# A change to a kernel

A Trainium2 kernel in raw Bass. Each change is traced through the code before it is run; then its result is given, and at the end why.

## The inputs

From the reference program:

~~~python
kernel_name = 'mk_adaln_d1_jaxref_r4_e2a5cf'
~~~

The reference program's inputs, by name, type and shape:

~~~text
L0_attn_hidden_states: float32 [4, 1024, 256]
L0_attn_Wq: float32 [1024, 256]
L0_attn_Wk: float32 [1024, 256]
L0_attn_Wv: float32 [1024, 256]
L0_attn_Wa: float32 [16, 256]
L0_attn_ba: float32 [16]
L0_attn_Wb: float32 [16, 256]
L0_attn_bb: float32 [16]
L0_attn_conv_q_w: float32 [1024, 1, 4]
L0_attn_conv_q_b: float32 [1024]
L0_attn_conv_k_w: float32 [1024, 1, 4]
L0_attn_conv_k_b: float32 [1024]
L0_attn_conv_v_w: float32 [1024, 1, 4]
L0_attn_conv_v_b: float32 [1024]
L0_attn_Wg: float32 [1024, 256]
L0_attn_bg: float32 [1024]
L0_attn_Wo: float32 [256, 1024]
L0_ffn_router_w: float32 [8, 256]
L0_ffn_w1: float32 [8, 512, 256]
L0_ffn_b1: float32 [8, 512]
L0_ffn_w2: float32 [8, 256, 512]
L0_ffn_b2: float32 [8, 256]
L0_c: float32 [4, 256]
L0_wmod: float32 [256, 1536]
~~~

## The kernel

This version passes the check below. Parts that the changes do not touch are left out, as marked.

~~~python
from contextlib import ExitStack
import concourse.bass as bass
from concourse import mybir
ALU = mybir.AluOpType
ACT = mybir.ActivationFunctionType
F32 = mybir.dt.float32
AX_X = mybir.AxisListType.X
P = 128
B, T, D = 4, 1024, 256
H, DH = 16, 64
C = H * DH
E, F = 8, 512
DC = D // P
M = C // P
FC = F // P
NT = T // P
G = 512
GH = T // G
GT = G // P
CLIP = 5.0
LN_EPS = 1e-5
# ... lines 22 to 28 stand in the diff
        def ps_in(stack):
            return lambda name, shape: stack.enter_context(nc.psum_tensor(name, shape, F32))
        def sem(name):
            return top.enter_context(nc.semaphore(name))
        sb = sb_in(top)
# ... lines 34 to 42 stand in the diff
        fmax = sb("fmax", [P, 1])
        flag = top.enter_context(nc.sbuf_tensor("flag", [P, 1], mybir.dt.int32))
        with ExitStack() as st:
            la, bt = sb_in(st)("log_alpha", [P, B * NT, H]), sb_in(st)("beta_tok", [P, B * NT, H])
            gate_logs(nc, sem, wab, bab_row, hT, la, bt)
            delta_fast(nc, sem, ident, wqkv, convp, tri_d, mask_d, hT, la, bt, ab_s, y_s, fmax)
        judge(nc, sem, fmax, flag)
        clipped = nc.values_load(flag[0:1, 0:1], min_val=0, max_val=1)
        with nc.If(clipped > 0):
# ... lines 52 to 68 stand in the diff
        wm = st.enter_context(nc.sbuf_tensor("wmod_sb", [P, DC, 6 * D], F32))
        absg = st.enter_context(nc.sbuf_tensor("gate_size", [P, 2 * B * D], F32))
        sgn = st.enter_context(nc.sbuf_tensor("gate_sign", [P, 2 * B * D], F32))
        raw = st.enter_context(nc.sbuf_tensor("gate_raw", [P, 2 * B * D], F32))
        ones = st.enter_context(nc.sbuf_tensor("ones_row", [P, P], F32))
# ... lines 74 to 77 left out
        def _(sp):
            sp.dma_start(c_sb[:], cT).then_inc(s_load, 16)
            sp.dma_start(wm[:], wmod).then_inc(s_load, 16)
            sp.dma_start(ident[:], ident_d).then_inc(s_load, 16)
# ... lines 82 to 87 stand in the diff
            nc.scalar.activation(sc[:], c_sb[:], ACT.Silu).then_inc(s_silu, 1)
        @block.vector
        def _(dve):
            nc.vector.memset(ones[:], 1.0).then_inc(s_v, 1)
            dve.wait_ge(s_v, 1)
            dve.wait_ge(s_silu, 1)
# ... lines 94 to 97 left out
            dve.wait_ge(s_col, 1)
            nc.vector.tensor_copy(modT[:], pm[:]).then_inc(s_v, 1)
            dve.wait_ge(s_v, 2)
            for part in (CA, CB):
                nc.vector.tensor_scalar(modT[:, 2 * part:2 * part + 2, :], modT[:, 2 * part:2 * part + 2, :], 1.0, None,
                                        ALU.add).then_inc(s_v, 1)
            dve.wait_ge(s_row, 1)
            nc.vector.tensor_copy(raw[:], pg[:].rearrange("p a d -> p (a d)")).then_inc(s_v, 1)
            dve.wait_ge(s_v, 5)
            nc.vector.tensor_scalar(sgn[:], raw[:], 0.0, 2.0, ALU.is_ge, ALU.mult).then_inc(s_v, 1)
            nc.vector.tensor_scalar(absg[:], raw[:], -1.0, None, ALU.mult).then_inc(s_v, 1)
            dve.wait_ge(s_v, 7)
            nc.vector.tensor_tensor(absg[:], absg[:], raw[:], ALU.max).then_inc(s_v, 1)
            nc.vector.tensor_scalar(sgn[:], sgn[:], -1.0, None, ALU.add).then_inc(s_v, 1)
# ... lines 112 to 119 stand in the diff
            pe.wait_ge(s_load, 80)
            pe.wait_ge(s_silu, 1)
            for j in range(12):
# ... lines 123 to 125 left out
            last.then_inc(s_col, 1)
# ... lines 127 to 133 left out
            last.then_inc(s_row, 1)
def norm_first(nc, sem, x, ident, modT, hT):
    s_x, s_st, s_ag, s_sq = sem("x_loaded"), sem("x_stats"), sem("x_moments"), sem("x_root")
    s_rs, s_n, s_t, s_e = sem("x_rstd"), sem("x_normed"), sem("x_turned"), sem("x_kept")
    with ExitStack() as st:
# ... lines 139 to 151 left out
        def _(act):
            act.wait_ge(s_ag, B * NT + 1)
            nc.scalar.activation(sd[:], mv[:, :, 1], ACT.Sqrt, bias=eps[:, 0:1]).then_inc(s_sq, 1)
        @block.vector
        def _(dve):
            nc.vector.memset(eps[:], LN_EPS).then_inc(s_ag, 1)
            dve.wait_ge(s_x, 16 * B)
            with dve.Fori(0, B * NT) as i:
                nc.vector.bn_stats(stats[:, bass.ds(i, 1), :], xs[:, bass.ds(i, 1), :]).then_inc(s_st, 1)
# ... lines 161 to 166 left out
            with dve.Fori(0, B * NT) as i:
                nc.vector.tensor_scalar(xs[:, bass.ds(i, 1), :], xs[:, bass.ds(i, 1), :], mv[:, bass.ds(i, 1), 0],
                                        rstd[:, bass.ds(i, 1)], ALU.subtract, ALU.mult).then_inc(s_n, 1)
# ... lines 170 to 188 left out
def gate_scalars(nc, sem, wab, bab, hT, ab_s):
    s_w, s_p, s_a, s_o = sem("ab_weights"), sem("ab_product"), sem("ab_sigmoid"), sem("ab_stored")
    with ExitStack() as st:
        w = st.enter_context(nc.sbuf_tensor("wab_sb", [P, DC, 2 * H], F32))
        bias = st.enter_context(nc.sbuf_tensor("bab_sb", [2 * H, 1], F32))
# ... lines 194 to 220 left out
def gate_logs(nc, sem, wab, bab_row, hT, la, bt):
    s_w, s_p, s_z, s_a, s_m = (sem("gl_weights"), sem("gl_product"), sem("gl_logits"), sem("gl_act"),
                               sem("gl_mins"))
    N = B * NT
    with ExitStack() as st:
        w = st.enter_context(nc.sbuf_tensor("gl_w", [P, DC, 2 * H], F32))
        bias = st.enter_context(nc.sbuf_tensor("gl_bias", [P, 2 * H], F32))
# ... lines 228 to 244 left out
        def _(dve):
            dve.wait_ge(s_w, 32)
            dve.wait_ge(s_p, 1)
            brow = bias[:].rearrange("p (a h) -> p a h", a=1).broadcast_to([P, N // 2, 2 * H])
            for i in range(2):
                nc.vector.tensor_tensor(z[:, i * N // 2:(i + 1) * N // 2, :], pz[:, i * N // 2:(i + 1) * N // 2, :],
                                        brow, ALU.add).then_inc(s_z, 1)
# ... lines 252 to 258 left out
        def _(act):
            act.wait_ge(s_z, 2)
            nc.scalar.activation(bt[:], z[:, :, H:2 * H], ACT.Sigmoid).then_inc(s_a, 1)
            nc.scalar.activation(az[:], z[:, :, 0:H], ACT.Abs).then_inc(s_a, 1)
            act.wait_ge(s_a, 2)
            nc.scalar.activation(az[:], az[:], ACT.Exp, scale=-1.0).then_inc(s_a, 1)
            act.wait_ge(s_a, 3)
            nc.scalar.activation(az[:], az[:], ACT.Ln, bias=1.0).then_inc(s_a, 1)
TRI64, TRI32, AFTER64, CHUNK0, CHUNK1 = range(5)
CH = 64
HB = 32
NCH = T // CH
NN = 2 * NT * 2
NG_K = 4
LIMIT = 4.99
def delta_fast(nc, sem, ident, wqkv, convp, tri_d, mask_d, hT, la, bt, ab_s, y_s, fmax):
    (s_turn, s_c, s_w, s_ar) = (sem("d_turn"), sem("d_const"), sem("d_weights"), sem("d_alpha_rows"))
    (s_proj, s_raw, s_tap, s_tp, s_silu) = (sem("d_proj"), sem("d_raw"), sem("d_taps"), sem("d_tap_part"),
# ... lines 277 to 283 left out
    (s_kk, s_T, s_kq, s_AT) = (sem("d_kk"), sem("d_T"), sem("d_kq"), sem("d_AT"))
    (s_x0, s_tq, s_sub, s_xt) = (sem("d_x_one"), sem("d_T_turned"), sem("d_subst"), sem("d_X_turned"))
    (s_p1, s_p1e, s_p2, s_p2e) = (sem("d_join1"), sem("d_join1_kept"), sem("d_join2"), sem("d_join2_kept"))
    (s_yk, s_yke, s_g, s_q) = (sem("d_yk"), sem("d_yk_kept"), sem("d_gamma_rows"), sem("d_q_decayed"))
    (s_U, s_Ue, s_S, s_Se, s_y, s_ye) = (sem("d_u"), sem("d_u_kept"), sem("d_s"), sem("d_s_kept"), sem("d_y"),
                                         sem("d_y_kept"))
# ... lines 290 to 296 stand in the diff
            return st.enter_context(nc.sbuf_tensor("d_" + name, [P, *shape], F32))
        tri = sb("tri", 5, P)
        msk = sb("msk", 2 * HB + CH)
# ... lines 300 to 310 stand in the diff
        R = [sb("R0", NN, DH), sb("R1", NN, DH)]
        KG = [sb("KG0", NN, DH), sb("KG1", NN, DH)]
        QA = [sb("QA0", NN, CH), sb("QA1", NN, CH)]
        ksq = KG[0]
        Lm_t = R[0]
# ... lines 316 to 329 stand in the diff
        zero = sb("zero", CH)
        msc = tap
        fm = sb("fm", 8)
        fone = sb("fone", 1)
        ps = st.enter_context(nc.psum_tensor("d_ps", [P, 8, G], F32))
        SA_, SB_, SC_, SD_ = ps[:, 0:2], ps[:, 2:4], ps[:, 4:6], ps[:, 6:8]
        def nview(pair, width):
            return pair.rearrange("p a (n c) -> p (a n) c", c=width)
        half = [slice(0, CH), slice(CH, P)]
# ... lines 339 to 342 left out
        def tile_heads(buf, rows, t8):
            return buf[rows].rearrange("p (b t h) c -> p b t (h c)", b=2, h=2)[:, :, t8, :]
        def wide(ap, n, width):
            return ap.rearrange("p (n a) -> p n a", a=1).broadcast_to([ap.shape[0], n, width])
        def mwide(ap, n):
# ... lines 348 to 365 stand in the diff
                                     ab_s[2 * m + h, 2 * bp + b2:2 * bp + b2 + 1, :].broadcast_to([DH, T])
                                     ).then_inc(s_ar, 16)
                sp.wait_ge(s_ye, 4 * (su + 1))
                for b2 in range(2):
                    sp.dma_start(y_s[2 * bp + b2, m], yT[:, b2, :]).then_inc(s_o, 16)
                sp.wait_ge(s_o, 32 * (su + 1))
                sp.wait_ge(s_end, su + 1)
# ... lines 373 to 396 stand in the diff
                                         ACT.Identity).then_inc(s_ktok, 1)
                act.wait_ge(s_sm, su + 1)
                nc.scalar.activation(ex4[:].rearrange("p a n -> p (a n)"), ps[:, 0, 0:4 * NN],
                                     ACT.Exp).then_inc(s_ex, 1)
                for i, (dst, pair) in enumerate(((Ed, SB_), (Eo, SC_))):
                    act.wait_ge(s_pd, su * 4 + (i + 1))
                    nc.scalar.activation(dst[:], nview(pair, HB), ACT.Exp).then_inc(s_ex, 1)
                for b2, pair in enumerate((SD_, SA_)):
                    act.wait_ge(s_pd, su * 4 + (b2 + 3))
                    for cp in range(2):
                        last = nc.scalar.activation(QA[cp][half[cp], b2 * 16:(b2 + 1) * 16, :],
                                                    nview(pair, CH)[half[cp]], ACT.Exp)
# ... lines 409 to 414 stand in the diff
                        rows = slice(cp * CH, cp * CH + HB)
                        last = nc.scalar.activation(Pp[rows, b2 * 16:(b2 + 1) * 16, :], nview(pair, HB)[rows, 0:16, :],
                                                    ACT.Identity)
                    last.then_inc(s_p1e, 1)
                for b2, pair in enumerate((SD_, SA_)):
                    act.wait_ge(s_p2, su * 2 + (b2 + 1))
                    for cp in range(2):
                        rows = slice(cp * CH, cp * CH + HB)
                        last = nc.scalar.activation(L[cp][rows, b2 * 16:(b2 + 1) * 16, HB:CH],
                                                    nview(pair, HB)[rows, 16:32, :], ACT.Identity, scale=-1.0)
                    last.then_inc(s_p2e, 1)
                for b2, pair in enumerate((SB_, SC_)):
                    act.wait_ge(s_yk, su * 2 + (b2 + 1))
                    for cp in range(2):
# ... lines 429 to 445 stand in the diff
            def body(bp, m, su):
                count = pool.compute_val(su + 1)
                pool.wait_ge(s_c, 32)
                pool.wait_ge(s_turn, count)
                nc.gpsimd.memset(X[:], 0.0).then_inc(s_x0, 1)
                count = pool.compute_val(su * 2 + 1)
                pool.wait_ge(s_c, 32)
                pool.wait_ge(s_x0, count)
                nc.gpsimd.memset(X[:].rearrange("p r c -> p (r c)")[:, 0:HB * HB:HB + 1], 1.0).then_inc(s_x0, 1)
                pool.wait_ge(s_sel, su * 2 + 2)
                nc.gpsimd.tensor_tensor(Lm_d[:], wide(lsu[:], NN, HB), mwide(mask_d32, NN), ALU.mult)
                nc.gpsimd.tensor_tensor(Lm_o[:], wide(lsu[:], NN, HB), mwide(mask_o32, NN), ALU.mult)
                nc.gpsimd.tensor_tensor(Lm_t[:], wide(lsu[:], NN, CH), mwide(mask_t64, NN), ALU.mult).then_inc(s_lm, 1)
                pool.wait_ge(s_ktok, su * 2 + 2)
                nc.gpsimd.tensor_tensor(ksq[:], ktok[:], ktok[:], ALU.mult).then_inc(s_ksq, 1)
                pool.wait_ge(s_ex, su * 5 + 5)
                nc.gpsimd.tensor_tensor(Ed[:], Ed[:], mwide(mask_d32, NN), ALU.mult).then_inc(s_em, 1)
                for cp in range(2):
                    pool.wait_ge(s_em, su * 3 + (cp + 1))
                    nc.gpsimd.tensor_tensor(QA[cp][half[cp]], QA[cp][half[cp]], mwide(mask_t64, NN)[half[cp]],
                                            ALU.mult).then_inc(s_em, 1)
                pool.wait_ge(s_em, su * 3 + 3)
                pool.wait_ge(s_n2, su + 1)
                for cp in range(2):
                    if cp:
                        pool.wait_ge(s_y0, su * 5 + 2)
                    nc.gpsimd.tensor_tensor(KG[cp][half[cp]], ktok[half[cp]], wide(ex4[half[cp], 1, :], NN, DH),
                                            ALU.mult).then_inc(s_y0, 1)
                    pool.wait_ge(s_y0, su * 5 + (2 * cp + 1))
                    rows = half[1 - cp]
                    nc.gpsimd.tensor_tensor(KG[cp][rows], wide(ex4[rows, 2 + cp, :], NN, DH),
                                            mwide(ident[:, rows], NN)[rows], ALU.mult).then_inc(s_y0, 1)
# ... lines 478 to 484 stand in the diff
                        pool.wait_ge(s_zt, su * 2 * NG_K + 2 * (g - 1))
                    nc.gpsimd.tensor_tensor(Z[g % 2][:], Ua[:], wide(kmax[:, :, g], NN, DH), ALU.mult).then_inc(s_z, 1)
            turns(pool, body)
        @block.vector
        def _(dve):
            dve.wait_ge(s_c, 32)
            nc.vector.memset(raw[:, :, 0:4], 0.0).then_inc(s_mx, 1)
            nc.vector.memset(zero[:], 0.0).then_inc(s_mx, 1)
            nc.vector.memset(L[0][HB:CH, :, 0:HB], 0.0).then_inc(s_mx, 1)
# ... lines 494 to 516 stand in the diff
                dve.wait_ge(s_rt, su + 1)
                nc.vector.tensor_scalar(rn[:], rt[:], NORM_EPS, None, ALU.max).then_inc(s_sc, 1)
                dve.wait_ge(s_sc, su * 5 + 1)
                nc.vector.reciprocal(rn[:], rn[:]).then_inc(s_sc, 1)
# ... lines 521 to 529 left out
                nc.vector.tensor_tensor(Ed[:], Ed[:], wide(cc[:], NN, HB), ALU.mult).then_inc(s_ec, 1)
                nc.vector.tensor_tensor(Eo[:], Eo[:], wide(cc[:], NN, HB), ALU.mult).then_inc(s_ec, 1)
                dve.wait_ge(s_ec, su * 2 + 2)
                for b2, pair in enumerate((SD_, SA_)):
                    dve.wait_ge(s_kk, su * 2 + (b2 + 1))
                    ns = slice(b2 * 16, (b2 + 1) * 16)
                    for q4 in range(4):
                        rows = slice(q4 * HB, (q4 + 1) * HB)
                        c0 = (q4 % 2) * HB
                        ins = nc.vector.tensor_tensor(by_head(Td[rows, ns, :]), hview(pair)[rows, :, :, c0:c0 + HB],
                                                      by_head(Ed[rows, ns, :]), ALU.mult)
                        if q4 % 2:
                            ins = nc.vector.tensor_tensor(by_head(To[rows, ns, :]), hview(pair)[rows, :, :, 0:HB],
                                                          by_head(Eo[rows, ns, :]), ALU.mult)
                    ins.then_inc(s_T, 1)
                dve.wait_ge(s_T, su * 2 + 2)
                nc.vector.transpose(Tq[:], Td[:].rearrange("p n s -> p s n")).then_inc(s_tq, 1)
                dve.wait_ge(s_em, su * 3 + 3)
                for b2, pair in enumerate((SD_, SA_)):
                    dve.wait_ge(s_kq, su * 2 + (b2 + 1))
                    ns = slice(b2 * 16, (b2 + 1) * 16)
                    for cp in range(2):
                        a = by_head(QA[cp][half[cp], ns, :])
                        ins = nc.vector.tensor_tensor(a, hview(pair)[half[cp]], a, ALU.mult)
                    ins.then_inc(s_AT, 1)
# ... lines 555 to 573 left out
                nc.vector.transpose(Xn[:].rearrange("p n c -> p c n"),
                                    X[:].rearrange("p r c -> p c r")).then_inc(s_xt, 1)
                for b2, pair in enumerate((SB_, SC_)):
                    dve.wait_ge(s_vt, su * 2 + (b2 + 1))
                    ns = slice(b2 * 16, (b2 + 1) * 16)
                    for cp in range(2):
                        ins = nc.vector.tensor_tensor(R[cp][half[cp], ns, :], nview(pair, DH)[half[cp]],
                                                      wide(brn[half[cp], ns], 16, DH), ALU.mult)
# ... lines 582 to 588 stand in the diff
                                                           arow[:, b2, c * CH:(c + 1) * CH], zero[:], 1.0,
                                                           ALU.mult, ALU.add)
                ins.then_inc(s_g, 1)
                dve.wait_ge(s_g, su + 1)
                for cp in range(2):
                    for h in range(2):
                        for b2 in range(2):
                            ins = nc.vector.tensor_tensor(
                                QA[cp][half[1 - cp], b2 * 16 + h:(b2 + 1) * 16:2, :],
                                qT[half[h], b2, :].rearrange("p (t a c) -> p t a c", a=2, c=CH)[:, :, cp, :],
                                grow[half[h], b2, :].rearrange("p (t a c) -> p t a c", a=2, c=CH)[:, :, cp, :],
                                ALU.mult)
                ins.then_inc(s_q, 1)
                dve.wait_ge(s_ktok, su * 2 + 2)
# ... lines 603 to 608 stand in the diff
                    dve.wait_ge(s_U, su * NCH + (c + 1))
# ... lines 610 to 620 stand in the diff
                    dve.wait_ge(s_zt, su * 2 * NG_K + (i + 1))
                    if i >= 2:
                        dve.wait_ge(s_r, su * 2 * NG_K + (i - 1))
                    for hf in range(2):
                        hs = slice(hf * G, (hf + 1) * G)
                        nc.vector.tensor_tensor_scan(
                            msc[:, i % 2, hs], arow[:, b2, hs], pair[:, hf, :],
                            0.0 if hf == 0 else msc[:, i % 2, G - 1:G], ALU.mult, ALU.add).then_inc(s_m, 1)
                        dve.wait_ge(s_m, su * 4 * NG_K + (2 * i + hf + 1))
# ... lines 630 to 633 left out
                nc.vector.tensor_tensor(fmax[:], fmax[:], fone[:], ALU.max).then_inc(s_end, 1)
            turns(dve, body)
            dve.wait_ge(s_end, TURNS)
# ... lines 637 to 655 stand in the diff
                        last = nc.tensor.transpose(nview(pair, P)[:, t8, :], kT[:, b2, t8 * P:(t8 + 1) * P],
# ... lines 657 to 663 stand in the diff
                last.then_inc(s_sm, 1)
                for a in range(2):
                    last = nc.tensor.matmul(SB_[:, a, :], tri[:, TRI32, :],
                                            Lm_d[:].rearrange("p n c -> p (n c)")[:, a * G:(a + 1) * G],
# ... lines 668 to 683 left out
                for b2, pair in enumerate((SB_, SC_)):
                    pe.wait_ge(s_silu, su * 6 + (5 + b2))
# ... lines 686 to 690 left out
                for other, order, s_done in ((kT, (SD_, SA_), s_kk), (qT, (SD_, SA_), s_kq)):
                    for b2, pair in enumerate(order):
                        freed, kept = (s_ex, su * 5 + (4 + b2)) if other is kT else (s_T, su * 2 + (b2 + 1))
                        count = pe.compute_val(kept)
                        pe.wait_ge(s_c, 32)
                        pe.wait_ge(freed, count)
                        for t8 in range(NT):
                            for h in range(2):
                                for cp in range(2):
                                    c = 2 * t8 + cp
                                    hr, cr = slice(h * DH, (h + 1) * DH), slice(cp * CH, (cp + 1) * CH)
                                    last = nc.tensor.matmul(hview(pair)[cr, t8, h, :],
                                                            kT[hr, b2, c * CH:(c + 1) * CH],
# ... lines 704 to 714 stand in the diff
                            last = nc.tensor.matmul(nview((SD_, SA_)[b2], HB)[lo, n % 16, :], To[hi, n, :],
                                                    L[cp][hi, n, HB:CH], start=True, stop=True)
                    last.then_inc(s_p1, 1)
                for b2 in range(2):
                    count = pe.compute_val(su * 2 + (b2 + 1))
                    pe.wait_ge(s_c, 32)
                    pe.wait_ge(s_p1e, count)
# ... lines 722 to 727 left out
                for b2, pair in enumerate((SB_, SC_)):
                    count, count1, count2 = (pe.compute_val(su * 2 + (b2 + 1)), pe.compute_val(su * 5 + 5),
                                             pe.compute_val(su * 2 + (b2 + 1)))
                    pe.wait_ge(s_c, 32)
                    pe.wait_ge(s_p2e, count)
                    pe.wait_ge(s_y0, count1)
# ... lines 734 to 753 left out
                for c in range(NCH):
                    cp = c % 2
                    if c:
                        pe.wait_ge(s_Se, su * (NCH - 1) + c)
# ... lines 758 to 784 left out
def judge(nc, sem, fmax, flag):
    s_v, s_g = sem("j_vector"), sem("j_all")
# ... lines 787 to 803 left out
def project(nc, sem, wqkv, convp, ones2, hT, qkv_s):
    s_w, s_p, s_raw, s_tap = sem("p_weights"), sem("p_product"), sem("p_raw"), sem("p_taps")
    s_silu, s_sq, s_nn, s_rt = sem("p_silu"), sem("p_square"), sem("p_norm2"), sem("p_norm")
    s_k, s_o, s_z = sem("p_kn"), sem("p_stored"), sem("p_zero")
    s_r, s_tick, s_st = sem("p_recip"), sem("p_tick"), sem("p_unit_stored")
    with ExitStack() as st:
        w = st.enter_context(nc.sbuf_tensor("wqkv_sb", [P, 2, 3, DC, P], F32))
        cw = st.enter_context(nc.sbuf_tensor("convp_sb", [P, 2, 3, 5], F32))
        raw = st.enter_context(nc.sbuf_tensor("raw", [P, 4 + T], F32))
        tap = st.enter_context(nc.sbuf_tensor("tap", [P, T], F32))
        res = st.enter_context(nc.sbuf_tensor("res", [P, 3, T], F32))
# ... lines 815 to 817 left out
        pp = st.enter_context(nc.psum_tensor("pp", [P, 2, T], F32))
# ... lines 819 to 846 left out
        def _(act):
            with act.Fori(0, M) as m:
                act.wait_ge(s_w, m * 32 + 32)
                for b in range(B):
                    for n in range(3):
# ... lines 852 to 859 left out
                        nc.scalar.activation(tap[:], pp[:, u % 2, :], ACT.Identity, bias=cw[:, 0, n, 4:5],
                                             scale=cw[:, 0, n, 3:4]).then_inc(s_raw, 1)
# ... lines 862 to 872 left out
        def _(dve):
            nc.vector.memset(raw[:, 0:4], 0.0).then_inc(s_z, 1)
            with dve.Fori(0, M) as m:
                dve.wait_ge(s_w, m * 32 + 32)
                for b in range(B):
                    for n in range(3):
                        u = 3 * b + n
                        dve.wait_ge(s_raw, 1 + m * (6 * B) + (2 * u + 2))
                        for i, k in enumerate((2, 1, 0)):
                            ins = nc.vector.scalar_tensor_tensor(
# ... lines 883 to 932 left out
def scan(nc, sem, ones2, qkv_s, ab_s, y_s):
# ... lines 934 to 936 left out
    s_ab, s_in, s_d, s_y, s_o = sem("s_ab"), sem("s_in"), sem("s_step"), sem("s_y"), sem("s_out")
    with ExitStack() as st:
        al = st.enter_context(nc.sbuf_tensor("alpha", [P, T], F32))
        be = st.enter_context(nc.sbuf_tensor("beta", [P, T], F32))
        S = st.enter_context(nc.sbuf_tensor("state", [P, HI, DH], F32))
        W = st.enter_context(nc.sbuf_tensor("outer", [P, HI, DH], F32))
        r = st.enter_context(nc.sbuf_tensor("seen", [P, HI], F32))
        u = st.enter_context(nc.sbuf_tensor("update", [P, HI], F32))
# ... lines 945 to 953 left out
        def _(pool):
# ... lines 955 to 960 left out
            with pool.Fori(0, NBK) as n:
# ... lines 962 to 975 left out
                for half in range(2):
                    for b in range(B):
                        pr = slice(half * 64 + b * H, half * 64 + (b + 1) * H)
                        pool.dma_start(y_s[b].rearrange("m (a j) t -> (m a) j t", a=2)
                                     [:, half * HI:(half + 1) * HI, bass.ds(n * TB, TB)], yb[pr]).then_inc(s_o, 16)
                pool.wait_ge(s_o, n * 128 + 128)
                pool.wait_ge(s_tick, 1 + n * 3 + 2)
                nc.gpsimd.tensor_tensor(tick[:], ones2[:, 0:8], ones2[:, 0:8], ALU.add).then_inc(s_tick, 1)
                pool.wait_ge(s_tick, 1 + n * 3 + 3)
                nc.gpsimd.tensor_tensor(tick2[:], ones2[:, 0:8], ones2[:, 0:8], ALU.add).then_inc(s_st, 1)
        @block.vector
        def _(dve):
# ... lines 988 to 992 left out
            with dve.Fori(0, NBK) as n:
# ... lines 994 to 996 left out
                with dve.Fori(0, TB) as t:
# ... lines 998 to 1005 left out
                    nc.vector.tensor_reduce(r[:], W[:], AX_X, ALU.add).then_inc(s_d, 1)
# ... lines 1007 to 1016 left out
                    nc.vector.scalar_tensor_tensor(out=S[:].rearrange("p i j -> p (i j)"),
# ... lines 1018 to 1020 left out
                                                   op1=ALU.add).then_inc(s_d, 1)
                    dve.wait_ge(s_d, base + 6)
                    nc.vector.tensor_scalar(S[:], S[:], CLIP, -CLIP, ALU.min, ALU.max).then_inc(s_d, 1)
                    dve.wait_ge(s_d, base + 7)
                    nc.vector.tensor_tensor(W[:], S[:], q_row, ALU.mult).then_inc(s_d, 1)
                    dve.wait_ge(s_d, base + 8)
                    nc.vector.tensor_reduce(yb[:, :, bass.ds(t, 1)].rearrange("p i a -> p (i a)"), W[:], AX_X,
# ... lines 1028 to 1034 stand in the diff
    with ExitStack() as st:
        wg_sb = st.enter_context(nc.sbuf_tensor("wg_sb", [P, DC, C], F32))
        bg_sb = st.enter_context(nc.sbuf_tensor("bg_sb", [P, M], F32))
        wo_sb = st.enter_context(nc.sbuf_tensor("wo_sb", [P, M, D], F32))
        y = st.enter_context(nc.sbuf_tensor("y", [P, 2, M, G], F32))
# ... lines 1040 to 1044 left out
        NG = B * GH
        @block.sync
        def _(sp):
            sp.dma_start(wg_sb[:], wg).then_inc(s_w, 16)
# ... lines 1049 to 1054 stand in the diff
                sp.dma_start(y[:, g % 2], y_s[g // GH].rearrange("m p t -> p m t")
# ... lines 1056 to 1062 stand in the diff
                    act.wait_ge(s_m, i - 1)
                nc.scalar.activation(g_sb[:, i % 2, :], pg[:, i % 2, :], ACT.Silu,
# ... lines 1065 to 1071 stand in the diff
                    i = g * M + m
                    dve.wait_ge(s_g, i + 1)
                    nc.vector.tensor_tensor(y[:, g % 2, m, :], y[:, g % 2, m, :], g_sb[:, i % 2, :],
                                            ALU.mult).then_inc(s_m, 1)
                for j in range(GT):
# ... lines 1077 to 1080 left out
                    nc.vector.tensor_tensor(tmp[:, i % 2, :], po[:, i % 2, 0:D], gates[:, 0, g // GH, :],
                                            ALU.mult).then_inc(s_t, 1)
                    dve.wait_ge(s_t, i + 1)
                    nc.vector.tensor_tensor(x1[:, i, :], x1[:, i, :], tmp[:, i % 2, :], ALU.add).then_inc(s_x1, 1)
# ... lines 1085 to 1091 stand in the diff
                    if i >= 2:
                        pe.wait_ge(s_g, i - 1)
                    for dc in range(DC):
                        last = nc.tensor.matmul(pg[:, i % 2, :], wg_sb[:, dc, m * P:(m + 1) * P],
                                                hT[:, dc, g * G:(g + 1) * G], start=(dc == 0), stop=(dc == DC - 1))
                    last.then_inc(s_gp, 1)
                pe.wait_ge(s_m, M * (g + 1))
# ... lines 1099 to 1106 left out
def norm_second(nc, sem, ident, modT, rw_sb, b2, x1, h2T, comb, acc):
# ... lines 1108 to 1110 left out
    s_v, s_x, s_c, s_cc = sem("n_vector"), sem("n_exp"), sem("n_comb_turned"), sem("n_comb_kept")
# ... lines 1112 to 1235 left out
def experts(nc, sem, w1, b1, w2, h2T, comb, acc):
    s_w = [sem("e_weights_even"), sem("e_weights_odd")]
    s_h, s_g, s_y, s_a = sem("e_up"), sem("e_gelu"), sem("e_down"), sem("e_acc")
    with ExitStack() as st:
        w1_sb = st.enter_context(nc.sbuf_tensor("w1_sb", [P, 2, DC, F], F32))
        w2_sb = st.enter_context(nc.sbuf_tensor("w2_sb", [P, 2, FC, D], F32))
        b1_sb = st.enter_context(nc.sbuf_tensor("b1_sb", [P, 2, FC], F32))
        hm = st.enter_context(nc.sbuf_tensor("hm", [P, 2, FC, G], F32))
        ph = st.enter_context(nc.psum_tensor("ph", [P, 4, G], F32))
        py = st.enter_context(nc.psum_tensor("py", [P, 4, G], F32))
# ... lines 1246 to 1256 left out
        def _(act):
            with act.Fori(0, E // 2) as e2:
                for p in range(2):
                    act.wait_ge(s_w[p], e2 * 48 + 48)
                    for g in range(NG):
# ... lines 1262 to 1266 left out
                        for f in range(FC):
                            act.wait_ge(s_h, e2 * (2 * NG * FC) + (i * FC + f + 1))
                            nc.scalar.activation(hm[:, i % 2, f, :], ph[:, f % 4, :], ACT.Gelu,
                                                 bias=b1_sb[:, p, f:f + 1]).then_inc(s_g, 1)
# ... lines 1271 to 1313 left out
def finish(nc, sem, gates, x1, acc, out):
    s_m, s_a, s_o = sem("f_scaled"), sem("f_sum"), sem("f_stored")
    with ExitStack() as st:
# ... lines 1317 to 1324 left out
        def _(dve):
            for i in range(B * NT):
                nc.vector.tensor_tensor(acc[:, i, :], acc[:, i, :], gates[:, 1, i // NT, :], ALU.mult).then_inc(s_m, 1)
            for i in range(B * NT):
                dve.wait_ge(s_m, i + 1)
                nc.vector.tensor_tensor(acc[:, i, :], acc[:, i, :], x1[:, i, :], ALU.add).then_inc(s_a, 1)
def kernel(**inputs):
# ... lines 1332 to 1337 left out
    wqkv = np.stack([cols(a["attn_W" + n]).reshape(P, DC, M, P) for n in "qkv"])
    convp = np.stack([np.concatenate([a[f"attn_conv_{n}_w"].reshape(C, 4), a[f"attn_conv_{n}_b"].reshape(C, 1)], 1)
                      .reshape(M, P, 5) for n in "qkv"])
    ident = np.eye(P, dtype=np.float32)
    ones2 = np.kron(np.eye(2, dtype=np.float32), np.ones((DH, DH), np.float32))
# ... lines 1343 to 1372 left out
    feeds, args = {}, []
    for name, v in arrays.items():
        v = np.ascontiguousarray(v)
        feeds[name + "_in"] = v
        args.append(nc.dram_tensor(name + "_in", v.shape, F32, kind="ExternalInput").ap())
    args.append(nc.dram_tensor("out_0", (P, B * NT, D), F32, kind="ExternalOutput").ap())
# ... lines 1379 to 1384 stand in the diff
    return got.transpose(1, 0, 2).reshape(B, T, D)
~~~

## The check

Each version is built for the chip and then run in the instruction-level simulator with its race detector on. The run must end, and the outputs must be finite and agree with the reference within bounds. A version can fail by a data race, a semaphore race, a deadlock, NaN or inf, wrong values, a read of memory that it has not written, or a refusal by the build. The simulator fills memory that was never written with NaN and refuses most reads of bytes that still belong to an earlier tile.

## Change 1, to the kernel above

~~~diff
--- before.py
+++ after.py
@@ -22,7 +22,7 @@
 NORM_EPS = 1e-12
 SA, CA, GA, SB, CB, GB = range(6)
 def adaln_delta_moe(nc, x, cT, wmod, wqkv, convp, wg, bg, wab, bab, wo, rw, w1, b1, w2, b2,
-                    ident_d, ones2_d, tri_d, mask_d, bab_row, out, qkv_s, ab_s, y_s):
+                    ident_d, ones2_d, tri_d, mask_d, bab_row, out, qkv_s, ab_s, y_s, gates_s):
     with ExitStack() as top:
         def sb_in(stack):
             return lambda name, shape: stack.enter_context(nc.sbuf_tensor(name, shape, F32))
@@ -34,9 +34,8 @@
         ident = sb("ident", [P, P])
         ones2 = sb("ones2", [P, P])
         modT = sb("modT", [P, 12, B])
-        gates = sb("gates", [P, 2, B, D])
         rw_sb = sb("rw_sb", [P, DC, E])
-        modulation(nc, top, sem, cT, wmod, rw, ident_d, ones2_d, ident, ones2, modT, gates, rw_sb)
+        modulation(nc, sem, cT, wmod, rw, ident_d, ones2_d, ident, ones2, modT, gates_s, rw_sb)
         hT = sb("hT", [P, DC, B * T])
         norm_first(nc, sem, x, ident, modT, hT)
         gate_scalars(nc, sem, wab, bab, hT, ab_s)
@@ -52,17 +51,19 @@
             project(nc, sem, wqkv, convp, ones2, hT, qkv_s)
             scan(nc, sem, ones2, qkv_s, ab_s, y_s)
         x1 = sb("x1", [P, B * NT, D])
-        attn_out(nc, sem, x, y_s, wg, bg, wo, hT, gates, x1)
+        gates = sb("gates", [P, 2, B, D])
+        attn_out(nc, sem, x, y_s, wg, bg, wo, gates_s, hT, gates, x1)
         h2T = hT
         comb = sb("comb", [P, B * NT, E])
         acc = sb("acc", [P, B * NT, D])
         norm_second(nc, sem, ident, modT, rw_sb, b2, x1, h2T, comb, acc)
         experts(nc, sem, w1, b1, w2, h2T, comb, acc)
         finish(nc, sem, gates, x1, acc, out)
-def modulation(nc, top, sem, cT, wmod, rw, ident_d, ones2_d, ident, ones2, modT, gates, rw_sb):
+def modulation(nc, sem, cT, wmod, rw, ident_d, ones2_d, ident, ones2, modT, gates_s, rw_sb):
     s_load, s_silu, s_bc = sem("mod_loaded"), sem("mod_silu"), sem("mod_spread")
-    s_col, s_row, s_v = sem("mod_columns"), sem("mod_rows"), sem("mod_vector")
+    s_col, s_row, s_v, s_o = sem("mod_columns"), sem("mod_rows"), sem("mod_vector"), sem("mod_stored")
     with ExitStack() as st:
+        gates = st.enter_context(nc.sbuf_tensor("gates_made", [P, 2 * B * D], F32))
         c_sb = st.enter_context(nc.sbuf_tensor("c_sb", [P, DC, B], F32))
         sc = st.enter_context(nc.sbuf_tensor("silu_c", [P, DC, B], F32))
         scb = st.enter_context(nc.sbuf_tensor("silu_c_spread", [P, DC, B, P], F32))
@@ -82,6 +83,9 @@
             sp.dma_start(ones2[:], ones2_d).then_inc(s_load, 16)
             sp.dma_start(rw_sb[:], rw).then_inc(s_load, 16)
             sp.wait_ge(s_load, 80)
+            sp.wait_ge(s_v, 11)
+            sp.dma_start(gates_s, gates[0:1, :]).then_inc(s_o, 16)
+            sp.wait_ge(s_o, 16)
         @block.scalar
         def _(act):
             act.wait_ge(s_load, 80)
@@ -112,8 +116,7 @@
             dve.wait_ge(s_v, 9)
             nc.vector.tensor_scalar(absg[:], absg[:], 0.25, None, ALU.max).then_inc(s_v, 1)
             dve.wait_ge(s_v, 10)
-            nc.vector.tensor_tensor(gates[:].rearrange("p a b d -> p (a b d)"), absg[:], sgn[:],
-                                    ALU.mult).then_inc(s_v, 1)
+            nc.vector.tensor_tensor(gates[:], absg[:], sgn[:], ALU.mult).then_inc(s_v, 1)
             dve.wait_ge(s_v, 11)
         @block.tensor
         def _(pe):
@@ -290,7 +293,8 @@
     (s_ua, s_z, s_zt, s_m, s_r, s_end, s_o) = (sem("d_u_abs"), sem("d_z"), sem("d_z_turned"), sem("d_bound"),
                                                sem("d_bound_max"), sem("d_end"), sem("d_stored"))
     s_mx = sem("d_max")
-    TURNS = (B // 2) * M
+    BP = B // 2
+    TURNS = BP * M
     U6 = [(n, b2) for n in (1, 0, 2) for b2 in range(2)]
     with ExitStack() as st:
         def sb(name, *shape):
@@ -300,11 +304,10 @@
         mask_d32, mask_o32, mask_t64 = msk[:, 0:HB], msk[:, HB:2 * HB], msk[:, 2 * HB:]
         w = sb("w", 3, DC, P)
         cw = sb("cw", 3, 5)
-        raw = sb("raw", 2, 4 + T)
+        raw = sb("raw", 6, 4 + T)
         tap = sb("tap", 2, T)
         qT, kT, vT = sb("qT", 2, T), sb("kT", 2, T), sb("vT", 2, T)
         res = [qT, kT, vT]
-        yT = vT
         lsu, bsu = sb("lsu", NN), sb("bsu", NN)
         ktok = sb("ktok", NN, DH)
         L = [sb("L0", NN, CH), sb("L1", NN, CH)]
@@ -316,14 +319,17 @@
         Pp, Xn = sb("Pp", NN, HB), sb("Xn", NN, HB)
         Lm_d, Lm_o = Pp, Xn
         ex4 = sb("ex4", 4, NN)
-        Ed, Eo = sb("Ed", NN, HB), sb("Eo", NN, HB)
+        EX = sb("EX", 2, HB, HB)
+        Ed, X, Eo = EX[:, 0], EX[:, 1], sb("Eo", NN, HB)
+        Td, To = Ed, Eo
+        Tq = sb("Tq", HB, HB)
+        grow = EX[:].rearrange("p a n c -> p a (n c)")
+        yT = grow
         Y0 = tap[:].rearrange("p a (n c) -> p (a n) c", c=DH)
         Z = KG
         Ua = ktok
-        Td, To, Tq, X = sb("Td", NN, HB), sb("To", NN, HB), sb("Tq", HB, HB), sb("X", HB, HB)
         tmp = Td
         arow = sb("arow", 2, T)
-        grow = raw[:, :, 4:]
         n2, rt, rn, brn, cc, yc = (sb("n2", NN), sb("rt", NN), sb("rn", NN), sb("brn", NN), sb("cc", NN),
                                    sb("yc", NN))
         kmax = sb("kmax", NN, NG_K)
@@ -348,18 +354,21 @@
             return ap.rearrange("p (a c) -> p a c", a=1).broadcast_to([P, n, ap.shape[1]])
         block = st.enter_context(nc.Block())
         def turns(eng, body):
-            with eng.Fori(0, B // 2) as bp:
-                with eng.Fori(0, M) as m:
-                    body(bp, m, bp * M + m)
+            with eng.Fori(0, M) as m:
+                for bp in range(BP):
+                    body(bp, m, m * BP + bp)
         @block.sync
         def _(sp):
             sp.dma_start(tri[:], tri_d).then_inc(s_c, 16)
             sp.dma_start(msk[:], mask_d).then_inc(s_c, 16)
             sp.sem_inc(s_turn, 1)
+            sp.dma_start(w[:], wqkv[0]).then_inc(s_w, 16)
+            sp.dma_start(cw[:], convp[0]).then_inc(s_w, 16)
             for su in range(TURNS):
-                bp, m = su // M, su % M
-                sp.dma_start(w[:], wqkv[m]).then_inc(s_w, 16)
-                sp.dma_start(cw[:], convp[m]).then_inc(s_w, 16)
+                m, bp = su // BP, su % BP
+                if bp == BP - 1:
+                    sp.dma_start(w[:], wqkv[(m + 1) % M]).then_inc(s_w, 16)
+                    sp.dma_start(cw[:], convp[(m + 1) % M]).then_inc(s_w, 16)
                 for b2 in range(2):
                     for h in range(2):
                         sp.dma_start(arow[h * DH:(h + 1) * DH, b2, :],
@@ -373,24 +382,29 @@
                 sp.sem_inc(s_turn, 1)
         @block.scalar
         def _(act):
+            def keep(i, turn, pair):
+                act.wait_ge(s_proj, turn * 6 + (i + 1))
+                nc.scalar.activation(raw[:, i, 4:], pair.rearrange("p a c -> p (a c)"), ACT.Identity).then_inc(s_raw, 1)
+            def tap_first(i, turn):
+                act.wait_ge(s_raw, turn * 6 + (i + 1))
+                if i >= 2:
+                    act.wait_ge(s_silu, turn * 6 + (i - 1))
+                nc.scalar.activation(tap[:, i % 2, :], raw[:, i, 4:], ACT.Identity, bias=cw[:, U6[i][0], 4:5],
+                                     scale=cw[:, U6[i][0], 3:4]).then_inc(s_tap, 1)
+            def silu(i, turn):
+                act.wait_ge(s_tp, turn * 36 + 6 * (i + 1))
+                nc.scalar.activation(res[U6[i][0]][:, U6[i][1], :], tap[:, i % 2, :], ACT.Silu).then_inc(s_silu, 1)
+            act.wait_ge(s_w, 32)
+            for i in range(6):
+                keep(i, 0, (SD_, SA_)[i % 2])
+            for i in range(2):
+                tap_first(i, 0)
+            for i in range(6):
+                silu(i, 0)
+                if i < 4:
+                    tap_first(i + 2, 0)
             def body(bp, m, su):
                 act.wait_ge(s_turn, su + 1)
-                act.wait_ge(s_w, su * 32 + 32)
-                def silu(i):
-                    n, b2 = U6[i]
-                    act.wait_ge(s_tap, su * 6 + (i + 1))
-                    nc.scalar.activation(res[n][:, b2, :], tap[:, i % 2, :], ACT.Silu).then_inc(s_silu, 1)
-                for i, (n, b2) in enumerate(U6):
-                    act.wait_ge(s_proj, su * 6 + (i + 1))
-                    if i >= 2:
-                        act.wait_ge(s_silu, su * 6 + (i - 1))
-                    pp = (SA_, SB_)[i % 2].rearrange("p a c -> p (a c)")
-                    nc.scalar.activation(raw[:, i % 2, 4:], pp, ACT.Identity)
-                    nc.scalar.activation(tap[:, i % 2, :], pp, ACT.Identity, bias=cw[:, n, 4:5],
-                                         scale=cw[:, n, 3:4]).then_inc(s_raw, 1)
-                    if i >= 1:
-                        silu(i - 1)
-                silu(5)
                 for b2, pair in enumerate((SC_, SD_)):
                     act.wait_ge(s_kt, su * 2 + (b2 + 1))
                     nc.scalar.activation(ktok[:, b2 * 16:(b2 + 1) * 16, :], nview(pair, DH),
@@ -409,6 +423,8 @@
                     last.then_inc(s_ex, 1)
                 act.wait_ge(s_n2, su + 1)
                 nc.scalar.activation(rt[:], n2[:], ACT.Sqrt).then_inc(s_rt, 1)
+                for i in range(6):
+                    keep(i, su + 1, (SD_, SA_)[i % 2])
                 for b2, pair in enumerate((SD_, SA_)):
                     act.wait_ge(s_p1, su * 2 + (b2 + 1))
                     for cp in range(2):
@@ -429,17 +445,33 @@
                         last = nc.scalar.activation(L[cp][half[1 - cp], b2 * 16:(b2 + 1) * 16, :],
                                                     nview(pair, CH)[half[1 - cp]], ACT.Identity)
                     last.then_inc(s_yke, 1)
-                for hf in range(2):
+                def keep_y(hf):
                     act.wait_ge(s_y, su * NCH + 8 * (hf + 1))
                     for b2 in range(2):
                         nc.scalar.activation(yT[:, b2, hf * G:(hf + 1) * G], ps[:, 2 * hf + b2, :],
                                              ACT.Identity).then_inc(s_ye, 1)
-                act.wait_ge(s_Ue, su * NCH + NCH)
+                def tiles_of(buf, cp, hf):
+                    return buf[half[cp]].rearrange("p (b t h) c -> p b t (h c)", b=2, h=2)[:, :, 4 * hf:4 * hf + 4, :]
+                def abs_u(hf):
+                    act.wait_ge(s_Ue, su * NCH + 8 * (hf + 1))
+                    for cp in range(2):
+                        last = nc.scalar.activation(tiles_of(Ua, cp, hf), tiles_of(R[cp], cp, hf), ACT.Abs)
+                    last.then_inc(s_ua, 1)
+                if bp == BP - 1:
+                    act.wait_ge(s_w, m * 32 + 64)
+                for i in range(2):
+                    tap_first(i, su + 1)
                 act.wait_ge(s_y0, su * 5 + 5)
                 act.wait_ge(s_km, su + 1)
-                for cp in range(2):
-                    last = nc.scalar.activation(Ua[half[cp]], R[cp][half[cp]], ACT.Abs)
-                last.then_inc(s_ua, 1)
+                for i in range(6):
+                    silu(i, su + 1)
+                    if i < 4:
+                        tap_first(i + 2, su + 1)
+                    if i == 3:
+                        keep_y(0)
+                        abs_u(0)
+                abs_u(1)
+                keep_y(1)
             turns(act, body)
         @block.gpsimd
         def _(pool):
@@ -478,7 +510,7 @@
                 pool.wait_ge(s_y0, su * 5 + 4)
                 pool.wait_ge(s_sc, su * 5 + 5)
                 nc.gpsimd.tensor_tensor(Y0, ktok[:], wide(yc[:], NN, DH), ALU.mult).then_inc(s_y0, 1)
-                pool.wait_ge(s_ua, su + 1)
+                pool.wait_ge(s_ua, su * 2 + 2)
                 pool.wait_ge(s_km, su + 1)
                 for g in range(NG_K):
                     if g >= 2:
@@ -494,23 +526,26 @@
             nc.vector.memset(L[1][CH + HB:P, :, 0:HB], 0.0).then_inc(s_mx, 1)
             nc.vector.memset(fmax[:], 0.0).then_inc(s_mx, 1)
             dve.wait_ge(s_mx, 5)
+            def tap_part(o, turn):
+                i, j, hf = o // 6, o % 6 // 2, o % 2
+                if j == 0:
+                    dve.wait_ge(s_tap, turn * 6 + (i + 1))
+                else:
+                    dve.wait_ge(s_tp, turn * 36 + (o - 1))
+                k, n = 2 - j, U6[i][0]
+                hs = slice(hf * G, (hf + 1) * G)
+                nc.vector.scalar_tensor_tensor(
+                    out=tap[:, i % 2, hs], in0=raw[:, i, 1 + k + hf * G:1 + k + (hf + 1) * G],
+                    scalar=cw[:, n, k:k + 1], in1=tap[:, i % 2, hs], op0=ALU.mult, op1=ALU.add).then_inc(s_tp, 1)
+            dve.wait_ge(s_w, 32)
+            for o in range(36):
+                tap_part(o, 0)
             def body(bp, m, su):
                 dve.wait_ge(s_turn, su + 1)
                 for dst, src in ((lsu, la), (bsu, bt)):
                     nc.vector.tensor_scalar(dst[:].rearrange("p (n h) -> p n h", h=2),
-                                            src[:, bass.ds(bp * 16, 16), bass.ds(m * 2, 2)], 1.0, None,
+                                            src[:, bp * 16:(bp + 1) * 16, bass.ds(m * 2, 2)], 1.0, None,
                                             ALU.mult).then_inc(s_sel, 1)
-                dve.wait_ge(s_w, su * 32 + 32)
-                for i, (n, b2) in enumerate(U6):
-                    dve.wait_ge(s_raw, su * 6 + (i + 1))
-                    for j, k in enumerate((2, 1, 0)):
-                        ins = nc.vector.scalar_tensor_tensor(
-                            out=tap[:, i % 2, :], in0=raw[:, i % 2, 1 + k:1 + k + T], scalar=cw[:, n, k:k + 1],
-                            in1=tap[:, i % 2, :], op0=ALU.mult, op1=ALU.add)
-                        if j < 2:
-                            ins.then_inc(s_tp, 1)
-                            dve.wait_ge(s_tp, su * 12 + (2 * i + j + 1))
-                    ins.then_inc(s_tap, 1)
                 dve.wait_ge(s_ksq, su + 1)
                 nc.vector.tensor_reduce(n2[:], ksq[:], AX_X,
                                         ALU.add).then_inc(s_n2, 1)
@@ -582,7 +617,7 @@
                     ins = nc.vector.memset(R[0][half[1], b2 * 16:b2 * 16 + 2, :], 0.0)
                     ins.then_inc(s_v0, 1)
                 dve.wait_ge(s_ar, su * 64 + 64)
-                dve.wait_ge(s_tap, su * 6 + 6)
+                dve.wait_ge(s_xt, su + 1)
                 for b2 in range(2):
                     for c in range(NCH):
                         ins = nc.vector.tensor_tensor_scan(grow[:, b2, c * CH:(c + 1) * CH],
@@ -603,6 +638,8 @@
                 nc.vector.tensor_reduce(kmax[:].rearrange("p n g -> p (n g)"),
                                         ktok[:].rearrange("p n (g c) -> p (n g) c", g=NG_K), AX_X, ALU.max,
                                         apply_absolute_value=True).then_inc(s_km, 1)
+                if bp == BP - 1:
+                    dve.wait_ge(s_w, m * 32 + 64)
                 for c in range(NCH):
                     t8, cp = c // 2, c % 2
                     rows = half[cp]
@@ -610,11 +647,16 @@
                     nc.vector.tensor_copy(tile_heads(R[cp], rows, t8),
                                           ps[rows, 6, 0:4 * DH].rearrange("p (b c) -> p b c", b=2)
                                           ).then_inc(s_Ue, 1)
+                    tap_part(2 * c, su + 1)
                     if c < NCH - 1:
                         dve.wait_ge(s_S, su * (NCH - 1) + (c + 1))
                         nc.vector.tensor_copy(tile_heads(R[1 - cp], rows, (c + 1) // 2),
                                               ps[rows, 7, 0:4 * DH].rearrange("p (b c) -> p b c", b=2)
                                               ).then_inc(s_Se, 1)
+                    tap_part(2 * c + 1, su + 1)
+                for o in range(2 * NCH, 36):
+                    tap_part(o, su + 1)
+                dve.wait_ge(s_silu, su * 6 + 12)
                 for i in range(2 * NG_K):
                     g, b2 = i // 2, i % 2
                     pair = (SC_, SD_)[i % 2]
@@ -637,19 +679,21 @@
         @block.tensor
         def _(pe):
             pe.wait_ge(s_c, 32)
+            def proj(i, turn, bp):
+                n, b2 = U6[i]
+                if i >= 2:
+                    pe.wait_ge(s_raw, turn * 6 + (i - 1))
+                for g in range(GH):
+                    for dc in range(DC):
+                        last = nc.tensor.matmul((SD_, SA_)[i % 2][:, g, :], w[:, n, dc, :],
+                                                hT[:, dc, (2 * bp + b2) * T + g * G:(2 * bp + b2) * T + (g + 1) * G],
+                                                start=(dc == 0), stop=(dc == DC - 1))
+                last.then_inc(s_proj, 1)
+            pe.wait_ge(s_w, 32)
+            for i in range(6):
+                proj(i, 0, 0)
             def body(bp, m, su):
                 pe.wait_ge(s_turn, su + 1)
-                pe.wait_ge(s_w, su * 32 + 32)
-                for i, (n, b2) in enumerate(U6):
-                    if i >= 2:
-                        pe.wait_ge(s_raw, su * 6 + (i - 1))
-                    pair = (SA_, SB_)[i % 2]
-                    for g in range(GH):
-                        for dc in range(DC):
-                            last = nc.tensor.matmul(pair[:, g, :], w[:, n, dc, :],
-                                                    hT[:, dc, bass.ds(bp * (2 * T) + (b2 * T + g * G), G)],
-                                                    start=(dc == 0), stop=(dc == DC - 1))
-                    last.then_inc(s_proj, 1)
                 for b2, pair in enumerate((SC_, SD_)):
                     pe.wait_ge(s_silu, su * 6 + (b2 + 1))
                     for t8 in range(NT):
@@ -657,7 +701,6 @@
                                                    ident[:])
                     last.then_inc(s_kt, 1)
                 pe.wait_ge(s_lm, su + 1)
-                pe.wait_ge(s_raw, su * 6 + 6)
                 for i, c in enumerate((TRI64, AFTER64, CHUNK0, CHUNK1)):
                     last = nc.tensor.matmul(ps[:, 0, i * NN:(i + 1) * NN], tri[:, c, :], lsu[:], start=True,
                                             stop=True)
@@ -704,11 +747,17 @@
                                                             other[hr, b2, c * CH:(c + 1) * CH],
                                                             start=True, stop=True)
                         last.then_inc(s_done, 1)
+                if bp == BP - 1:
+                    pe.wait_ge(s_w, m * 32 + 64)
+                for i in range(6):
+                    if i < 2:
+                        pe.wait_ge(s_AT, su * 2 + (i + 1))
+                    proj(i, su + 1, (bp + 1) % BP)
                 for b2 in range(2):
-                    count, count1 = pe.compute_val(su + 1), pe.compute_val(su * 2 + (b2 + 1))
+                    count, count1 = pe.compute_val(su + 1), pe.compute_val(su * 6 + (11 + b2))
                     pe.wait_ge(s_c, 32)
                     pe.wait_ge(s_xt, count)
-                    pe.wait_ge(s_AT, count1)
+                    pe.wait_ge(s_raw, count1)
                     for n in range(b2 * 16, (b2 + 1) * 16):
                         for cp in range(2):
                             lo, hi = slice(cp * CH, cp * CH + HB), slice(cp * CH + HB, (cp + 1) * CH)
@@ -1028,7 +1077,7 @@
                                             ALU.add).then_inc(s_d, 1)
                 dve.wait_ge(s_d, n * (TB * NS) + (TB * NS + 1))
                 nc.vector.tensor_copy(r[:], u[:]).then_inc(s_y, 1)
-def attn_out(nc, sem, x, y_s, wg, bg, wo, hT, gates, x1):
+def attn_out(nc, sem, x, y_s, wg, bg, wo, gates_s, hT, gates, x1):
     s_y = [sem("o_y_even"), sem("o_y_odd")]
     s_w, s_gp, s_g = sem("o_weights"), sem("o_gate_product"), sem("o_gate")
     s_m, s_op, s_t, s_x1 = sem("o_gated"), sem("o_product"), sem("o_scaled"), sem("o_x1")
@@ -1049,6 +1098,8 @@
             sp.dma_start(bg_sb[:], bg).then_inc(s_w, 16)
             sp.dma_start(wo_sb[:], wo).then_inc(s_w, 16)
             sp.dma_start(x1[:], x).then_inc(s_w, 16)
+            sp.dma_start(gates[:].rearrange("p a b d -> p (a b d)"),
+                         gates_s.broadcast_to([P, 2 * B * D])).then_inc(s_w, 16)
             for g in range(NG):
                 if g >= 2:
                     sp.wait_ge(s_op, GT * (g - 1))
@@ -1056,7 +1107,7 @@
                              [:, :, (g % GH) * G:(g % GH + 1) * G]).then_inc(s_y[g % 2], 16)
         @block.scalar
         def _(act):
-            act.wait_ge(s_w, 64)
+            act.wait_ge(s_w, 80)
             for i in range(NG * M):
                 act.wait_ge(s_gp, i + 1)
                 if i >= 2:
@@ -1065,7 +1116,7 @@
                                      bias=bg_sb[:, i % M:i % M + 1]).then_inc(s_g, 1)
         @block.vector
         def _(dve):
-            dve.wait_ge(s_w, 64)
+            dve.wait_ge(s_w, 80)
             for g in range(NG):
                 dve.wait_ge(s_y[g % 2], 16 * (g // 2 + 1))
                 for m in range(M):
@@ -1085,7 +1136,7 @@
             dve.wait_ge(s_x1, NG * GT)
         @block.tensor
         def _(pe):
-            pe.wait_ge(s_w, 64)
+            pe.wait_ge(s_w, 80)
             for g in range(NG):
                 for m in range(M):
                     i = g * M + m
@@ -1379,6 +1430,7 @@
     args.append(nc.dram_tensor("qkv_scratch", (3, B, M, P, T), F32, kind="Internal").ap())
     args.append(nc.dram_tensor("ab_scratch", (2 * H, B, T), F32, kind="Internal").ap())
     args.append(nc.dram_tensor("y_scratch", (B, M, P, T), F32, kind="Internal").ap())
+    args.append(nc.dram_tensor("gates_scratch", (1, 2 * B * D), F32, kind="Internal").ap())
     adaln_delta_moe(nc, *args)
     r = run_bass_kernel_spmd(nc, [feeds], core_ids=[0])
     got = np.asarray(r.results[0]["out_0"]).reshape(P, B * NT, D)
~~~

### Trace

1. Hunks in order.
- `gates_s`: new DRAM scratch argument. `gates` leaves the top of the kernel; `modulation` makes `gates_made`, stores row 0 on `s_o`, and `attn_out` reloads it with a broadcast, its `s_w` waits going from 64 to 80.
- `TURNS = BP * M`; the loop is over `m`, with `bp` unrolled, and su = 2m+bp.
- `raw` grows from 2 to 6 planes. `EX` holds `Ed`, `X`, `grow` and `yT`; `Td, To = Ed, Eo`.
- sync: `w`/`cw` are loaded once per `m`, one turn ahead.
- scalar: `keep`, `tap_first` and `silu` run for turn su+1; `keep_y` and `abs_u` are split by half.
- gpsimd: `s_ua` target becomes su*2+2.
- vector: 36 `tap_part` per turn, spread over the chunk loop; `grow` waits `s_xt`; a new wait on `s_silu`.
- tensor: `proj` moves to SD_/SA_ after kk/kq; `pe.wait_ge(s_raw, su * 6 + 6)` is removed; p1 waits `s_raw` su*6+11+b2.

2. Gates. `s_v` counts 1, 2, 4, 5, 7, 9, 10, 11, so `sp.wait_ge(s_v, 11)` follows the product. The store is drained by `sp.wait_ge(s_o, 16)`, and the same queue later issues the load. Row 0 stands for all rows, because the product comes from `silu_c_spread` on P columns. Five DMAs give 80, and scalar, vector and tensor all wait 80. `finish` uses the reloaded `gates`. The signature and argument order agree, with `gates_scratch` appended last. Lines 74 to 77 are left out, so a use of the removed `top` there cannot be excluded.

3. Space in the delta stage, per partition. `raw` goes from 8224 to 24672, +16448. `EX`+`Eo`+`Tq` are 16384 against six buffers of 4096, -8192; top-level `gates` goes, -8192. Net +64.
Total:
- top: 512+512+192+64+32768+8, and `la`/`bt` 4096, make 38152.
- delta: tri 2560, msk 512, w 3072, cw 60, raw 24672, tap 8192, q/k/v 24576, lsu/bsu 256, ktok 8192, L/R/KG/QA 65536, Pp/Xn 8192, ex4 512, EX 8192, Eo 4096, Tq 4096, arow 8192, six small 768, kmax 512, zero/fm/fone 292, make 172480.
- Sum 210632. The Trainium skill's SBUF page gives about 208 KiB usable, 212992. About 2.3 KiB is left, and padding of a few small tensors does not use it.

4. Weights. `s_w` is 32 after the first pair. At su=1 (m=0, bp=1) the second pair is issued, giving 64, and the readers for turn 2 wait `m * 32 + 64` = 64. At m=7 the value is 288 on both sides and `wqkv[(m + 1) % M]` is plane 0. Could the reload at su=1 overwrite `w` while turn 1 reads it? Turn 1's `proj` and taps run in body 0, where the vector engine does all 36 parts and waits `s_silu` su*6+12 before `s_end`; sync waits `s_end` 1 before going on. No reader remains.

5. Tap arithmetic. For tile i, op o depends on o-2 (same half, previous tap); `s_tp >= turn*36 + (o-1)` covers ops 0 to o-2. Start column 1+k+hf*G matches the old slice. `silu(i)` waits 6*(i+1). `tap_first(i)` waits `s_silu` turn*6+(i-1), which frees plane i%2 after tile i-2. First trip, turn 0: `s_tap` targets 1 to 6. Last body: turn 16, with `s_silu` 15*6+12 = 102 = 17*6.

6. Does the interleaving deadlock? At c=0 the vector engine needs `s_tap` tile 0; scalar issues that after the yk copies, which U(0) also needs. At c=6, o=12 needs tile 2, whose `silu(0)` needs ops 0 to 5, done at c=2. At c=12, o=24 needs `silu(2)`, op 17 at c=8. At c=15, o=30 needs `silu(3)`, op 23 at c=11. `tap_first(5)` precedes `keep_y(0)` in scalar order, so the vector engine never depends on that wait inside the loop. After the loop ops 32 to 35 let `silu(5)` finish, and only then is `s_silu` +12 demanded.

7. Planes of `tap` are also `Y0` and `msc`. `tap_first(0, su+1)` follows both `s_yk` waits, so the Y0 product is finished. `msc` writes follow `s_silu` su*6+12. Gpsimd's Y0 in body 0 comes after `s_ktok`, which scalar raises after the whole prologue. That aliasing holds.

8. `kT`/`qT`/`vT` are overwritten early. `silu(0, su+1)` waits `s_km`; the vector engine reaches that reduce after waiting `s_kq`, `s_vt` and issuing the `qT` products. `silu(2)` for `qT` additionally needs op 17 at c=8, which comes behind several `s_U` waits. A reader of `kT` among tensor lines 758 to 784 is not visible.

9. `EX`. `Td` is written in place over `Ed` with identical slices, and `To` over `Eo` likewise. `grow` covers `Ed` and `X`; `dve.wait_ge(s_xt, su + 1)` proves the X transpose done, and `Td`/`tmp` are used earlier on the vector engine. `yT` covers `grow`: its last printed readers end in `s_q`, before y can exist. Next turn's memset of `X` waits `s_turn`, raised after `s_o`, so the y store has read its bytes.

10. PSUM. `proj` 0 and 1 for su+1 wait `s_AT` su*2+1 and +2, when SD_ and SA_ have been read; later ones wait `s_raw` of i-2. p1 waits su*6+11 (tile 4, SD_) and +12 (tile 5, SA_). The removed `s_raw` wait protected SA_/SB_: bank 0 now is last read by `keep_y` or, in body 0, by prologue `keep(5)`. The first is closed by `s_ye`, sync and `s_turn`; the second by `s_silu`, since all prologue keeps precede every silu on scalar. SB_ is covered the same way.

11. `abs_u(1)` now precedes `keep_y(1)`, so `s_ua` no longer implies the last y matmul. Gpsimd then overwrites KG as `Z`. The KG contents (decayed k and a diagonal) belong to the S update, whose 15 results precede U(15); QA belongs to y. The matmul lines are left out, so this rests on the visible construction. `abs_u(0)` reads t8 0 to 3 of `R[cp][half[cp]]` after 8 `s_Ue`; the vector engine writes later tiles or the other half. Those do not overlap. `keep_y(0)` reads banks 0 and 1 while the second half goes to 2 and 3.

12. `raw`: for su >= 1, `keep(i, su+1)` writes after `s_turn` su+1, and the old taps were consumed before `s_end` su; in body 0 it follows scalar's prologue `silu` calls, which wait `s_tp` up to 36. The memset touches columns 0:4 only, and five increments still match `s_mx` 5.

13. Weighing: no printed line gives a failure. The riskiest new access is `grow`/`yT` over `Ed` and `X`, closed by `dve.wait_ge(s_xt, su + 1)` and by `s_o` before `s_turn`. Remaining doubt lies in the unseen scan matmuls and in register use of the doubled body. The forecast is a pass.

Verdict before the run: it passes the check (chance of passing: 82 in 100).

### Result

The version passed the check.

## Why change 1 passed

A near version failed with a data race:

~~~text
RaceCondition: Single-core race (core 0)
READ(d_tap) without proper synchronization with prior op WRITE(d_tap) which is DVE instruction #382, but this READ is only synchronized with DVE instructions through #378.
[cut]
~~~

From that version to this one:

~~~diff
--- before.py
+++ after.py
@@ -655,5 +655,5 @@
                                               ).then_inc(s_Se, 1)
                     tap_part(2 * c + 1, su + 1)
-                for o in range(2 * NCH - 1, 36):
+                for o in range(2 * NCH, 36):
                     tap_part(o, su + 1)
                 dve.wait_ge(s_silu, su * 6 + 12)
~~~

The easiest place to break is the split convolution. `tap_part` updates `tap` in place, and only `j > 0` ops wait on `s_tp`; a `j == 0` op waits on `s_tap` alone, trusting that the vector engine has not written that half of the plane since `tap_first` filled it. `silu` counts exactly 36 increments a turn: `turn * 36 + 6 * (i + 1)`.

The chunk loop issues ops 0 to 31 and `range(2 * NCH, 36)` adds 32 to 35, each once. `range(2 * NCH - 1, 36)` repeats op 31: tile 5, `j` 0, second half. The repeat reads what the first op 31 wrote, with no `s_tp` wait between.

The message fits. U(15) on the tensor engine waits for the 15th `s_Se`, so the vector engine is known complete through that copy. If waits carry no id, that copy is #378, then op 29, the `s_Ue` copy, op 30 and op 31 as #382. The reader is not named; the second op 31 is likely. The rule comes from the message; the Trainium skill's VectorE page likewise says queue order does not make a same-engine read-after-write safe.

The repeat would also add one tap twice and make 37 increments, so `silu(5)` could start before op 35 (not run).

The trace in hindsight. The forecast was right. Steps 5 and 6 decided it: the `o-1` wait covers ops 0 to o-2, and ops 32 to 35 follow the loop, so 36 ops run once each. Step 5's dependence of op o on o-2 holds only for `j > 0`. The trace did not remark that `j == 0` ops have no `s_tp` wait, which is what the near version exposes, and it named another buffer as riskiest. Steps 2, 8 and 11 rested partly on left-out lines (a use of `top`, a late reader of `kT`, the readers of KG and QA), and the padding in step 3 was a guess. The pass settles those doubts for the build and simulator; it settles nothing about the chip.

To carry over. When a chain of in-place vector ops is split and spread over another loop, check that the loop and its remainder issue each op exactly once, and that every read of an earlier result is covered by a semaphore wait or an explicit drain.
